# A change to a kernel

A Trainium2 kernel in Tile for eight cores. Each change is traced through the code before it is run; then its result is given, and at the end why.

## The inputs

From the reference program:

~~~python
kernel_name = 'mk_sandwich_d1_jaxref_r8_547120'
~~~

The reference program's inputs, by name, type and shape, before any split over the cores:

~~~text
L0_attn_hidden_states: bfloat16 [1, 1024, 512]
L0_attn_in_proj_w: bfloat16 [18560, 512]
L0_attn_conv_w: bfloat16 [10240, 1, 4]
L0_attn_conv_b: bfloat16 [10240]
L0_attn_dt_bias: bfloat16 [128]
L0_attn_A_log: bfloat16 [128]
L0_attn_D: bfloat16 [128]
L0_attn_norm_w: bfloat16 [8192]
L0_attn_out_proj_w: bfloat16 [512, 8192]
L0_ffn_w_gate: bfloat16 [1376, 512]
L0_ffn_w_up: bfloat16 [1376, 512]
L0_ffn_w_down: bfloat16 [512, 1376]
~~~

## The kernel

This version passes the check below.

~~~python
import numpy as np
import ml_dtypes
import concourse.tile as tile
import concourse.bass as bass
from concourse import mybir
BF = mybir.dt.bfloat16
F32 = mybir.dt.float32
I32 = mybir.dt.int32
AF = mybir.ActivationFunctionType
OP = mybir.AluOpType
ALL = [list(range(8))]
PSUM = bass.MemoryType.PSUM
EIGHT = ("core_a", "core_b", "hbm")
NC = 8
H = 16
EPS = 1e-5
MAGIC = 12582912.0
NI = 11
NDIAG = (2, 1)
EARLY = [0, 1, 2, 3]
POOLD = (1, 2, 3)
CT_ = 0.5 - 2.0 ** -17
def input_shard_spec():
    return {
        "L0_attn_dt_bias": (EIGHT,),
        "L0_attn_A_log": (EIGHT,),
        "L0_attn_D": (EIGHT,),
        "L0_attn_norm_w": (EIGHT,),
        "L0_attn_out_proj_w": (None, EIGHT),
        "L0_ffn_w_gate": (EIGHT, None),
        "L0_ffn_w_up": (EIGHT, None),
        "L0_ffn_w_down": (EIGHT, None),
    }
def _consts():
    ident = np.eye(128, dtype=np.float32)
    sel = np.zeros((128, 240), np.float32)
    for p in range(128):
        sel[p, 112 + p % 16] = 1.0
    mov = np.zeros((128, 4, 128), np.float32)
    vb = np.zeros((128, 4, 32), np.float32)
    for j in range(4):
        for s in range(3):
            vb[:, j, 12 + s] = 1.0
            for h in range(4):
                mov[32 * j + 4 * s + h, h, :] = 1.0
    pen_s = np.zeros((4, 32, 128), np.float32)
    pen_m = np.zeros((4, 32, 4, 128), np.float32)
    for b in range(32):
        for i in range(4):
            pen_s[:, b, 4 * b + i] = 2.0 ** (36 * i)
            if i < 3:
                pen_m[:, b, :, 4 * b + i] = -(2.0 ** (14 - 36 * (i + 1)))
        pen_m[:, b, :, 0:4 * b] = -(2.0 ** 17)
    cat = np.concatenate([ident, sel, pen_m.reshape(128, 512), vb.reshape(128, 128), pen_s.reshape(128, 128),
                          mov.reshape(128, 512)], axis=1)
    tri = np.triu(np.ones((128, 128), np.float32))
    return cat.astype(ml_dtypes.bfloat16), np.concatenate([tri, np.ones((128, 128), np.float32)], axis=1)
def kernel(tc, ins, outs):
    nc = tc.nc
    v, sc, gp, pe, sy = nc.vector, nc.scalar, nc.gpsimd, nc.tensor, nc.sync
    x_d = ins["L0_attn_hidden_states"]
    w_d = ins["L0_attn_in_proj_w"]
    cw_d = ins["L0_attn_conv_w"]
    cb_d = ins["L0_attn_conv_b"]
    out_d = outs[0]
    cbf, cf32 = _consts()
    cbf_d = nc.inline_tensor(cbf, name="cst_bf")
    cf_d = nc.inline_tensor(cf32, name="cst_f32")
    from contextlib import ExitStack
    with ExitStack() as es:
        P1 = es.enter_context(tc.tile_pool(name="one", bufs=1))
        PW = es.enter_context(tc.tile_pool(name="work", bufs=2))
        PX = es.enter_context(tc.tile_pool(name="px", bufs=5))
        PLm = es.enter_context(tc.tile_pool(name="plm", bufs=8))
        PM = es.enter_context(tc.tile_pool(name="pm", bufs=8, space=PSUM))
        ph1 = ExitStack()
        PB = ph1.enter_context(tc.tile_pool(name="ph1", bufs=1))
        PC = ph1.enter_context(tc.tile_pool(name="cacc", bufs=8))
        def mt():
            return PM.tile([128, 512], F32, name="m", tag="m")
        def tt():
            return mt()[:].bitcast(BF)
        pid = sy.partition_id()
        ET = mybir.EngineType
        ms = ExitStack()
        ms.enter_context(tc.manual_schedule())
        xo = PW.tile([128, 512], BF, name="xo", tag="z")
        sy.dma_start(out=xo[:], in_=x_d[0, :, :].rearrange("(h t) d -> h t d", h=2)[:, bass.ds(pid * 64, 64), :])
        cst = P1.tile([128, 1136], BF, name="cst")
        sc.dma_start(out=cst[:, 0:128], in_=cbf_d[:, 0:128])
        ident = cst[:, 0:128]
        sel = cst[:, 128:368]
        pen_m = cst[:, 368:880]
        vbc = cst[:, 880:1008]
        pen_s = cst[:, 1008:1136]
        sm = P1.tile([128, 3, 16], BF, name="sm")
        for i, n in enumerate(("dt_bias", "A_log", "D")):
            sc.dma_start(out=sm[:, i, :], in_=ins["L0_attn_" + n][:].unsqueeze(0).to_broadcast([128, 16]))
        sc.preload_act_table_set("natural_log_exp_and_others")
        sc.dma_start(out=cst[:, 128:1136], in_=cbf_d[:, 128:1136])
        apid = sc.partition_id()
        cwb = PB.tile([128, 10, 4], BF, name="cwb")
        cbb = PB.tile([128, 10], BF, name="cbb")
        for (j0, n, r0) in ((8, 1, apid * 128 + 8192), (9, 1, apid * 128 + 9216), (0, 8, apid * 1024)):
            sc.dma_start(out=cwb[:, j0:j0 + n, :], in_=cw_d[bass.ds(r0, 128 * n), :, :].rearrange("(t p) o k -> p t (o k)", p=128))
            sc.dma_start(out=cbb[:, j0:j0 + n], in_=cb_d[bass.ds(r0, 128 * n)].rearrange("(t p) -> p t", p=128))
        cf = P1.tile([128, 256], F32, name="cf")
        tri, ones = cf[:, 0:128], cf[:, 128:256]
        natw = P1.tile([128, 18, 512], BF, name="natw", tag="WgT")
        slot = [0]
        def load_w(row0, n):
            t = natw[:, slot[0]:slot[0] + 2, :]
            slot[0] += 2
            sy.dma_start(out=t[:, 0:n, :], in_=w_d[bass.ds(row0, 128 * n), :].rearrange("(t p) d -> p t d", p=128))
            return t
        nat = {}
        nat["bc"] = natw[:, 16:18, :]
        sy.dma_start(out=nat["bc"][:, 0, :], in_=w_d[bass.ds(pid * 128 + 16384, 128), :])
        sy.dma_start(out=nat["bc"][:, 1, :], in_=w_d[bass.ds(pid * 128 + 17408, 128), :])
        ndt = PW.tile([16, 512], BF, name="ndt", tag="xw")
        sy.dma_start(out=ndt[:], in_=w_d[bass.ds(pid * 16 + 18432, 16), :])
        nat["x0"] = load_w(pid * 1024 + 8192, 2)
        nat["x1"] = load_w(pid * 1024 + 8192 + 256, 2)
        nwb = PB.tile([128, 8], BF, name="nwb")
        def stats(src, n, nm):
            st = PW.tile([128, v.BN_STATS_DIM], F32, name="st" + nm, tag="st")
            mv = PW.tile([128, v.BN_AGGR_DIM], F32, name="mv" + nm, tag="mv")
            v.bn_stats(st[0:n, :], src)
            v.bn_aggr(mv[0:n, :], st[0:n, :])
            return mv
        mhalf = P1.tile([128, 1], F32, name="mhalf")
        v.memset(mhalf[:], -0.5)
        oneb = P1.tile([128, 1], BF, name="oneb")
        v.memset(oneb[:], 1.0)
        def rstd(out, var):
            v.tensor_scalar(out, var, EPS, None, OP.add)
            return gp.tensor_tensor(out, out, mhalf[0:out.shape[0], :], OP.pow)
        mv = stats(xo[:], 128, "a")
        rs = PW.tile([128, 1], F32, name="rs", tag="rs")
        first_pow = rstd(rs[:], mv[:, 1:2])
        ho = PW.tile([128, 512], BF, name="ho", tag="z")
        first_ho = v.tensor_scalar(ho[:], xo[:], mv[:, 0:1], rs[:], OP.subtract, OP.mult)
        pt = tt()
        for k in range(4):
            pe.transpose(pt[:, 128 * k:128 * k + 128], ho[:, 128 * k:128 * k + 128], ident)
        hTms = [PW.tile([128, 256], BF, name="hTm%d" % h, tag="xw") for h in range(2)]
        hTm = hTms[1]
        for h in range(2):
            first_hTm = v.tensor_copy(hTms[h][:].rearrange("p (k t) -> p k t", k=4),
                                      pt[:, 0:512].rearrange("p (k t) -> p k t", k=4)[:, :, 64 * h:64 * h + 64])
        hTs = [PB.tile([128, 8, 256], BF, name="hT%d" % h) for h in range(2)]
        with tc.collective(replica_groups=ALL, shared_outs=[t[:] for t in hTs], sems=2) as cc:
            incs_ = [cc.remote_dma_broadcast_einops(hTs[h][:], hTms[h][:], remote_sem=cc.sems[h],
                                                    repeat="R p f -> S p R f") for h in range(2)]
            for h in range(2):
                cc.wait_inc(cc.sems[h], incs_[h], acquire=[hTs[h][:]])
        hTv = [t[:].rearrange("p r (k t) -> p r k t", k=4) for t in hTs]
        gate_d = nc.dram_tensor("gate_d", [1, 1], BF)
        sy.dma_start(out=gate_d[:, :], in_=hTm[0:1, 0:1])
        nat["x2"] = load_w(pid * 1024 + 8192 + 512, 2)
        sy.dma_start(out=cf[:], in_=cf_d[:, :])
        nat["x3"] = load_w(pid * 1024 + 8192 + 768, 2)
        for i in range(4):
            nat["g%d" % i] = load_w(pid * 1024 + 256 * i, 2)
        sy.dma_start(out=nwb[:], in_=ins["L0_attn_norm_w"][:].rearrange("(t p) -> p t", p=128))
        cw = P1.tile([128, 10, 4], F32, name="cw")
        cb = P1.tile([128, 10], F32, name="cb")
        nw = P1.tile([128, 8], F32, name="nw")
        smf = P1.tile([128, 3, 16], F32, name="smf")
        DI = P1.tile([128, 16, 128], BF, name="DI")
        vbig = PB.tile([128, 8, 128], BF, name="vbig", tag="dg")
        Dl = P1.tile([128, 16], BF, name="Dl")
        sc.copy(smf[:], sm[:])
        gp.tensor_copy(vbig[:], vbc.unsqueeze(1).to_broadcast([128, 8, 128]))
        WT = PB.tile([128, 18, 4, 128], BF, name="WT")
        def wtrans(src, j, n, eng):
            p = tt()
            for t in range(n):
                for k in range(4):
                    pe.transpose(p[:, (t * 4 + k) * 128:(t * 4 + k + 1) * 128], src[:, t, 128 * k:128 * k + 128], ident)
            dst = WT[:, j:j + n, :, :].rearrange("p a k c -> p (a k c)")
            if eng:
                sc.copy(dst, p[:, 0:n * 512])
            else:
                v.tensor_copy(dst, p[:, 0:n * 512])
        def wx(i, eng):
            wtrans(nat["x%d" % i], 2 * i, 2, eng)
        def wg(i, eng):
            wtrans(nat["g%d" % i], 10 + 2 * i, 2, eng)
        xpre = PB.tile([128, 10, 516], BF, name="xpre")
        halo = PB.tile([128, 10, 3], BF, name="halo")
        v.memset(xpre[:, :, 0:3], 0.0)
        BT = PB.tile([128, 512], BF, name="BT")
        CT = P1.tile([128, 1024], BF, name="CT")
        Btok = P1.tile([128, 8, 128], BF, name="Btok")
        xtok = {}
        Gm = P1.tile([128, 8, 128], BF, name="Gm")
        acc = {}
        def proj(j, hf):
            ps = mt()
            for k in range(4):
                pe.matmul(ps[:], WT[:, j, k, :], hTv[hf][:, :, k, :], start=(k == 0), stop=(k == 3))
            return ps
        def UP(j, hf):
            ps = proj(j, hf)
            sc.copy(xpre[:, j, 3:515], ps[:])
        def UC(j, hf, part=(0, 4)):
            k0 = 0 if j >= 8 else NDIAG[hf]
            if part[0] == 0:
                if j >= 8:
                    acc[j, hf] = BT[:] if j == 8 else CT[:, 512 * hf:512 * hf + 512]
                else:
                    acc[j, hf] = PC.tile([128, 512], BF, name="ca", tag="ca")[:]
            a = acc[j, hf]
            for k in range(max(k0, part[0]), part[1]):
                if k == k0:
                    v.tensor_scalar(a, xpre[:, j, k:k + 512], cw[:, j, k:k + 1], cb[:, j:j + 1], OP.mult, OP.add)
                else:
                    v.scalar_tensor_tensor(a, xpre[:, j, k:k + 512], cw[:, j, k:k + 1], a, OP.mult, OP.add)
        WdtT = PB.tile([128, 4, 16], BF, name="WdtT")
        p = tt()
        for k in range(4):
            pe.transpose(p[:, 16 * k:16 * k + 16], ndt[:, 128 * k:128 * k + 128], ident[0:16, 0:16])
        v.tensor_copy(WdtT[:].rearrange("p k c -> p (k c)"), p[:, 0:64])
        wtrans(nat["bc"], 8, 2, 0)
        wx(0, 0)
        Aneg = P1.tile([128, 16], F32, name="Aneg")
        sc.activation(Aneg[:], smf[:, 1, :], AF.Exp)
        v.tensor_scalar(Aneg[:], Aneg[:], -1.0, None, OP.mult)
        wx(1, 1)
        def keep(k, src):
            junk = mt()
            w = src.shape[-1]
            for _ in range(k):
                pe.matmul(junk[:, 0:w], ident, src, start=True, stop=True)
        UP(8, 0)
        sc.copy(cw[:], cwb[:])
        sc.copy(cb[:], cbb[:])
        pd = mt()
        for c in range(NC):
            for k in range(4):
                for b in range(2):
                    pe.matmul(pd[64 * b:64 * b + 64, 16 * c:16 * c + 16], hTv[c // 4][:, 2 * (c % 4) + b, k, :],
                              WdtT[:, k, :], start=(k == 0), stop=(k == 3))
        def small(nm):
            return (P1 if nm in ("dec", "wdt") else PB).tile([128, 128], F32, name=nm)
        def c8(t):
            return t[:].rearrange("p (c h) -> p c h", c=8)
        dtr, dta, dtv, adt = small("dtr"), small("dta"), small("dtv"), small("adt")
        acs, tot, dec, wdt, vv = (small(n) for n in ("acs", "tot", "dec", "wdt", "vv"))
        v.tensor_tensor(c8(dtr), pd[:, 0:128].rearrange("p (c h) -> p c h", c=8),
                        smf[:, 0, :].unsqueeze(1).to_broadcast([128, 8, 16]), OP.add)
        v.tensor_copy(Dl[:], smf[:, 2, :])
        sc.activation(dta[:], dtr[:], AF.Abs)
        sc.activation(dta[:], dta[:], AF.Exp, scale=-1.0)
        sc.activation(dta[:], dta[:], AF.Ln, bias=1.0)
        v.scalar_tensor_tensor(dtv[:], dtr[:], 0.0, dta[:], OP.max, OP.add)
        v.tensor_tensor(c8(adt), c8(dtv), Aneg[:].unsqueeze(1).to_broadcast([128, 8, 16]), OP.mult)
        v.tensor_scalar(vv[:], dtv[:], 1e-30, None, OP.max)
        UP(9, 0)
        wx(2, 1)
        pa = mt()
        pe.matmul(pa[:, 0:128], tri, adt[:], start=True, stop=True)
        pe.matmul(pa[:, 128:256], ones, adt[:], start=True, stop=True)
        sc.activation(vv[:], vv[:], AF.Ln)
        stat = PB.tile([128, 8, 128], BF, name="stat")
        acs3 = PB.tile([128, 3, 128], BF, name="acs3")
        mov = P1.tile([128, 8, 512], BF, name="mov", tag="gate1")
        for j in range(4):
            sy.dma_start(out=mov[32 * j:32 * j + 12, :, :],
                         in_=cbf_d[32 * j:32 * j + 12, 1136:1648].unsqueeze(1).to_broadcast([12, 8, 512]))
        n1, n2 = [], []
        def FWL():
            for nm in ("L0_ffn_w_gate", "L0_ffn_w_up"):
                t = PW.tile([128, 2, 512], BF, name="n1", tag="cu")
                sy.dma_start(out=t[:, 0, :], in_=ins[nm][0:128, :])
                sy.dma_start(out=t[0:44, 1, :], in_=ins[nm][128:172, :])
                n1.append(t)
            t = PW.tile([64, 1376], BF, name="n2", tag="state")
            sy.dma_start(out=t[:], in_=ins["L0_ffn_w_down"][:, :])
            n2.append(t)
        def split(src, put, eng, nm, hook=None):
            cur = src
            for s in range(3):
                put(s, cur)
                if hook:
                    hook(s)
                if s < 2:
                    nb = PW.tile([128, 128], BF, name="nb", tag="nb") if nm == "a" else Btok[:, 7, :]
                    nr = PW.tile([128, 128], F32, name="nr", tag="nr") if nm == "a" else (dtr, dta)[s]
                    eng.tensor_copy(nb[:], cur[:])
                    eng.tensor_tensor(nr[:], cur[:], nb[:], OP.subtract)
                    cur = nr
        def put_v(s, cur):
            gp.tensor_copy(vbig[:].rearrange("p c (j r) -> p c j r", j=4)[:, :, :, 4 * s:4 * s + 4],
                          cur[:].rearrange("p (c j h) -> p c j h", c=8, j=4))
        def put_a(s, cur):
            v.tensor_copy(acs3[:, s, :].rearrange("p (j c h) -> p c j h", c=8, j=4),
                          cur[:].rearrange("p (c j h) -> p c j h", c=8, j=4))
        def fill(i):
            if i < 2:
                UP(i, 0)
                UC(8, 0, (i, i + 1))
        v.tensor_copy(acs[:], pa[:, 0:128])
        gp.tensor_tensor(vv[:], vv[:], acs[:], OP.subtract)
        split(acs, put_a, v, "a", fill)
        UP(2, 0)
        p = tt()
        for i in range(3):
            pe.transpose(p[:, 128 * i:128 * i + 128], acs3[:, i, :], ident)
        aT = PB.tile([128, 3, 128], BF, name="aT")
        v.tensor_copy(aT[:].rearrange("p s l -> p (s l)"), p[:, 0:384])
        aD = nc.dram_tensor("aD", [128, 3, 128], BF)
        sy.dma_start(out=aD[:, :, :], in_=aT[:])
        for j in range(4):
            sy.dma_start(out=mov[32 * j + 12:32 * j + 15, :, :].rearrange("s c (h l) -> s (c h) l", h=4),
                         in_=aD[32 * j:32 * j + 32, :, :].rearrange("a s l -> s a l"))
        FWL()
        split(vv, put_v, gp, "v")
        v.tensor_copy(tot[:], pa[:, 128:256])
        v.tensor_tensor(wdt[:], tot[:], acs[:], OP.subtract)
        ub = PB.tile([128, 128], BF, name="ub")
        sc.activation(ub[:], acs[:], AF.Exp)
        sc.activation(dec[:], tot[:], AF.Exp)
        sc.activation(wdt[:], wdt[:], AF.Exp)
        UC(8, 0, (2, 4))
        wx(3, 1)
        UP(3, 0)
        UC(9, 0, (0, 2))
        p = tt()
        for c in range(NC):
            pe.transpose(p[:, 128 * c:128 * c + 128], vbig[:, c, :], ident)
        v.tensor_copy(stat[:].rearrange("p c s -> p (c s)"), p[:])
        p = tt()
        pe.transpose(p[:, 0:128], ub[:], ident)
        uT = PB.tile([128, 128], BF, name="uT")
        v.tensor_copy(uT[:], p[:, 0:128])
        v.tensor_tensor(wdt[:], wdt[:], dtv[:], OP.mult)
        uD = nc.dram_tensor("uD", [128, 128], BF)
        sy.dma_start(out=uD[:, :], in_=uT[:])
        UP(4, 0)
        UC(9, 0, (2, 4))
        UP(5, 0)
        UC(0, 0)
        Ls = {}
        lastf = [None, None, None]
        manual = [True]
        def act(out, src, f):
            if lastf[0] != f:
                lastf[0], lastf[2] = f, lastf[1]
            if manual[0] or lastf[2] is None:
                lastf[1] = sc.activation(out, src, f)
            else:
                with tc.issue_after(lastf[2].ins):
                    lastf[1] = sc.activation(out, src, f)
        def exp_table():
            with tc.issue_after(lastf[1].ins):
                sc.preload_act_table_set("natural_log_exp_and_others")
        def decay(c):
            es_ = [mt() for _ in range(4)]
            Ls[c] = PLm.tile([128, 16, 128], BF, name="L", tag="L")
            for j, e in enumerate(es_):
                q = slice(32 * j, 32 * j + 32)
                pe.matmul(e[:], pen_s[q, :], pen_m[q, :], start=True, stop=False, tile_position=(32 * j, 0))
            for j, e in enumerate(es_):
                pe.matmul(e[:], stat[32 * j:32 * j + 15, c, :], mov[32 * j:32 * j + 15, c, :],
                          start=False, stop=True, tile_position=(32 * j, 0))
            for j, e in enumerate(es_):
                act(Ls[c][:, 4 * j:4 * j + 4, :].rearrange("p h l -> p (h l)"), e[:], AF.Exp)
        gp.tensor_tensor(DI[:], ident.unsqueeze(1).to_broadcast([128, 16, 128]),
                         Dl[:].unsqueeze(2).to_broadcast([128, 16, 128]), OP.mult)
        mx = max(NDIAG)
        dg = PB.tile([128, 8, mx, 128], BF, name="dg", tag="dg")
        gp.tensor_tensor(dg[:], ident.unsqueeze(1).unsqueeze(1).to_broadcast([128, 8, mx, 128]),
                         cw[:, 0:8, 0:mx].unsqueeze(3).to_broadcast([128, 8, mx, 128]), OP.mult)
        def silu(out, src):
            return act(out, src, AF.Silu)
        def BCa(hf):
            o = 512 * hf
            silu(BT[:], BT[:])
            silu(CT[:, o:o + 512], CT[:, o:o + 512])
        def BC(hf):
            BCa(hf)
            BCb(hf)
        def BCb(hf):
            o = 512 * hf
            p = tt()
            for c in range(4):
                pe.transpose(p[:, 128 * c:128 * c + 128], BT[:, 128 * c:128 * c + 128], ident)
            v.tensor_copy(Btok[:, 4 * hf:4 * hf + 4, :].rearrange("p c s -> p (c s)"), p[:, 0:512])
            pg = mt()
            for c in range(4):
                q = o + 128 * c
                pe.matmul(pg[:, 128 * c:128 * c + 128], BT[:, 128 * c:128 * c + 128], CT[:, q:q + 128], start=True, stop=True)
            v.tensor_copy(Gm[:, 4 * hf:4 * hf + 4, :].rearrange("p c s -> p (c s)"), pg[:])
        def XT(c):
            hf, o = c // 4, 128 * (c % 4)
            nd = NDIAG[hf]
            xtok[c] = PX.tile([128, 1024], BF, name="xt", tag="xt")
            for g in range(2):
                ps = mt()
                for jj in range(4):
                    j = 4 * g + jj
                    q = slice(128 * jj, 128 * jj + 128)
                    pe.matmul(ps[:, q], acc[j, hf][:, 128 * (c % 4):128 * (c % 4) + 128], ident, start=True, stop=(nd == 0))
                    for k in range(nd):
                        pe.matmul(ps[:, q], xpre[:, j, o + k:o + k + 128], dg[:, j, k, :], start=False, stop=(k == nd - 1))
                silu(xtok[c][:, 512 * g:512 * g + 512], ps[:])
        gates = [None, None]
        def GT(j, hf):
            if gates[hf] is None:
                gates[hf] = P1.tile([128, 8, 512], BF, name="gate%d" % hf, tag="gate%d" % hf)
            ps = proj(10 + j, hf)
            silu(gates[hf][:, j, :], ps[:])
        WoT = P1.tile([128, 8, 512], BF, name="WoT")
        won = []
        wonb = P1.tile([128, 8, 512], BF, name="wonb", tag="gate0")
        def WOL():
            for i in range(4):
                won.append(wonb[:, 2 * i:2 * i + 2, :])
                sy.dma_start(out=won[i].rearrange("p a b -> p (a b)"), in_=ins["L0_attn_out_proj_w"][128 * i:128 * i + 128, :])
        def WO(jj):
            p = tt()
            for a in range(2):
                j = 2 * jj + a
                for i in range(4):
                    pe.transpose(p[:, (4 * a + i) * 128:(4 * a + i + 1) * 128],
                                 won[i].rearrange("p a b -> p (a b)")[:, 128 * j:128 * j + 128], ident)
            for a in range(2):
                j = 2 * jj + a
                v.tensor_scalar(WoT[:, j, :], p[:, 512 * a:512 * a + 512], nw[:, j:j + 1], None, OP.mult)
        recv = [P1.tile([128, 514], BF, name="recv%d" % c) for c in range(NC)]
        cus, states, zs, sqs = {}, {}, {}, {}
        def h64(ap):
            return ap.rearrange("p (h e) -> p h e", e=64)
        def CL(c):
            cus[c] = PW.tile([128, 16, 128], BF, name="cu", tag="cu")
            sy.dma_start(out=cus[c][:].rearrange("p h l -> p (h l)"),
                         in_=uD[16 * c:16 * c + 16, :].rearrange("h l -> (h l)").unsqueeze(0).to_broadcast([128, 2048]))
        def ML(c):
            M = Ls[c]
            v.tensor_tensor(M[:], M[:], Gm[:, c, :].unsqueeze(1).to_broadcast([128, 16, 128]), OP.mult)
        def MD(c):
            gp.tensor_tensor(Ls[c][:], Ls[c][:], DI[:], OP.add)
        def MU(c):
            if c > 0:
                cu = cus[c]
                v.tensor_tensor(cu[:], cu[:], CT[:, 128 * c:128 * c + 128].unsqueeze(1).to_broadcast([128, 16, 128]), OP.mult)
        def MC(c):
            ML(c)
            MU(c)
        xws, sds = {}, {}
        def SA(c):
            xws[c] = PW.tile([128, 1024], BF, name="xw", tag="xw")
            gp.tensor_tensor(h64(xws[c][:]), h64(xtok[c][:]),
                             wdt[:, 16 * c:16 * c + 16].unsqueeze(2).to_broadcast([128, 16, 64]), OP.mult)
        def SD(c):
            sds[c] = P1.tile([128, 1024], BF, name="sd", tag="sd")
            gp.tensor_tensor(h64(sds[c][:]), h64(states[c - 1][:]),
                             dec[:, 16 * c:16 * c + 16].unsqueeze(2).to_broadcast([128, 16, 64]), OP.mult)
        def SB(c):
            new = PW.tile([128, 1024], BF, name="state", tag="state")
            for g in range(2):
                s5 = slice(512 * g, 512 * g + 512)
                pS = mt()
                pe.matmul(pS[:], Btok[:, c, :], xws[c][:, s5], start=True, stop=True)
                if c > 0:
                    v.tensor_tensor(new[:, s5], pS[:], sds[c][:, s5], OP.add)
                else:
                    v.tensor_copy(new[:, s5], pS[:])
            states[c] = new
        def Y(c):
            hf, cq = c // 4, c % 4
            M = Ls[c]
            z = PW.tile([128, 8, 128], BF, name="z", tag="z")
            sq = P1.tile([128, 8, 128], BF, name="sq", tag="sq")
            zs[c], sqs[c] = z, sq
            for g in range(2):
                py = mt()
                for jj in range(4):
                    for b in range(2):
                        h = 8 * g + 2 * jj + b
                        o = py[64 * b:64 * b + 64, 128 * jj:128 * jj + 128]
                        xh = xtok[c][:, 64 * h:64 * h + 64]
                        pe.matmul(o, xh, M[:, h, :], start=True, stop=False)
                        if c not in POOLD:
                            pe.matmul(o, xh, DI[:, h, :], start=False, stop=(c == 0))
                        if c > 0:
                            pe.matmul(o, states[c - 1][:, 64 * h:64 * h + 64], cus[c][:, h, :], start=False, stop=True)
                v.tensor_tensor(z[:, 4 * g:4 * g + 4, :], py[:].rearrange("p (j l) -> p j l", j=4),
                                gates[hf][:, 4 * g:4 * g + 4, 128 * cq:128 * cq + 128], OP.mult)
                sc.activation(sq[:, 4 * g:4 * g + 4, :].rearrange("p j l -> p (j l)"), py[:], AF.Square)
        def OPJ(c):
            z, sq = zs[c], sqs[c]
            ob, os = mt(), mt()
            last = c == NC - 1
            outs_ = ((ob, 0, 288), (mt(), 288, 512)) if last else ((ob, 0, 512),)
            def part(j):
                for o, a, b in outs_:
                    pe.matmul(o[:, a:b], z[:, j, :], WoT[:, j, a:b], start=(j == 0), stop=(j == 7))
            for j in range(7):
                part(j)
            for j in range(8):
                pe.matmul(os[:, 0:1], sq[:, j, :], oneb[:], start=(j == 0), stop=(j == 7))
            part(7)
            snd = PW.tile([128, 514], BF, name="snd", tag="snd")
            if c == NC - 1:
                sc.copy(snd[:, 0:288], ob[:, 0:288])
            else:
                sc.copy(snd[:, 0:512], ob[:])
            v.tensor_scalar(snd[:, 512:513], os[:, 0:1], EPS / 8192.0, None, OP.mult)
            v.scalar_tensor_tensor(snd[:, 513:514], os[:, 0:1], EPS / 8192.0, snd[:, 512:513], OP.mult, OP.subtract)
            if c == NC - 1:
                v.tensor_copy(snd[:, 288:512], outs_[1][0][:, 288:512])
            with tc.collective(replica_groups=ALL, shared_outs=[recv[c][:]], sems=1) as cc:
                inc = cc.remote_dma_broadcast_einops(recv[c][:], snd[:], remote_sem=cc.sems[0],
                                                     rearrange="R (S t) e -> S (R t) e")
                cc.wait_inc(cc.sems[0], inc, acquire=[recv[c][:]])
        WgTp = P1.tile([128, 8 * 1376 + 32], BF, name="WgT", tag="WgT")
        WgT = WgTp[:, 0:8 * 1376].rearrange("p (a r c) -> p a r c", a=8, r=8)
        WdT = P1.tile([128, NI, 8, 64], BF, name="WdT")
        wgs = [P1.tile([128, 4, 172], BF, name="wgs%d" % a, tag=("sd", "sq")[a]) for a in range(2)]
        wds = PW.tile([128, NI, 64], BF, name="wds", tag="z")
        def FW(a):
            p = tt()
            if a < 2:
                for k in range(4):
                    pe.transpose(p[:, 172 * k:172 * k + 128], n1[a][:, 0, 128 * k:128 * k + 128], ident)
                    pe.transpose(p[:, 172 * k + 128:172 * k + 172], n1[a][0:44, 1, 128 * k:128 * k + 128], ident[0:44, 0:44])
                v.tensor_copy(wgs[a][:].rearrange("p k c -> p (k c)"), p[:, 0:688])
            else:
                v.memset(wds[96:128, 10, :], 0.0)
                for i in range(NI):
                    w = 128 if i < 10 else 96
                    src = n2[0][:, 128 * i:128 * i + w]
                    pe.transpose(p[0:w, 64 * i:64 * i + 64], src, ident[0:64, 0:64])
                v.tensor_scalar(wds[:, 0:10, :].rearrange("p i c -> p (i c)"), p[:, 0:640], 128.0, None, OP.mult)
                v.tensor_scalar(wds[0:96, 10, :], p[0:96, 640:704], 128.0, None, OP.mult)
        def FWX():
            with tc.collective(replica_groups=ALL, shared_outs=[WgTp[:, 0:8 * 1376], WdT[:]], sems=3) as cc:
                for i, (o, w) in enumerate(((WgT[:, 0:4, :, :], wgs[0]), (WgT[:, 4:8, :, :], wgs[1]), (WdT[:], wds))):
                    n = cc.remote_dma_broadcast_einops(o, w[:], remote_sem=cc.sems[i], repeat="R p a c -> S p a R c")
                    cc.wait_inc(cc.sems[i], n, acquire=[o])
        def pad():
            v.memset(WgTp[:, 8 * 1376:8 * 1376 + 32], 0.0)
        def halo_out():
            gp.tensor_copy(halo[:], xpre[:, :, 512:515])
            gp.tensor_copy(xpre[:, :, 0:3], halo[:])
        UP(6, 0)
        decay(0)
        UC(1, 0)
        WOL()
        wg(0, 1)
        UC(2, 0)
        UP(7, 0)
        wg(1, 1)
        UC(3, 0)
        sc.copy(nw[:], nwb[:])
        wg(2, 1)
        UC(4, 0)
        decay(1)
        BCa(0)
        UC(5, 0)
        UC(6, 0)
        UC(7, 0)
        FW(0)
        keep(4, WT[:, 0, :, :].rearrange("p k c -> p (k c)"))
        FW(1)
        FW(2)
        ms.close()
        ms.enter_context(tc.manual_schedule(engines={ET.Pool, ET.SP}))
        manual[0] = False
        pad()
        CL(1)
        CL(2)
        XT(0)
        BCb(0)
        SA(0)
        FWX()
        MC(0)
        XT(1)
        wg(3, 1)
        SA(1)
        WO(0)
        WO(1)
        WO(2)
        WO(3)
        GT(0, 0)
        GT(1, 0)
        SB(0)
        SD(1)
        XT(2)
        SA(2)
        GT(2, 0)
        MC(1)
        XT(3)
        halo_out()
        MD(1)
        UP(8, 1)
        SB(1)
        UP(9, 1)
        GT(3, 0)
        UC(8, 1)
        GT(4, 0)
        GT(5, 0)
        UC(9, 1)
        GT(6, 0)
        GT(7, 0)
        BCa(1)
        exp_table()
        Y(0)
        SD(2)
        SB(2)
        SA(3)
        UP(0, 1)
        BCb(1)
        decay(2)
        OPJ(0)
        UP(1, 1)
        UC(0, 1)
        Y(1)
        CL(3)
        decay(3)
        MC(2)
        MD(2)
        UP(2, 1)
        SD(3)
        SB(3)
        UC(1, 1)
        OPJ(1)
        decay(4)
        UP(3, 1)
        MC(3)
        MD(3)
        UC(2, 1)
        UP(4, 1)
        decay(5)
        Y(2)
        CL(4)
        UP(5, 1)
        UC(3, 1)
        UP(6, 1)
        decay(6)
        OPJ(2)
        UC(4, 1)
        Y(3)
        CL(5)
        SD(4)
        UP(7, 1)
        UC(5, 1)
        decay(7)
        OPJ(3)
        UC(6, 1)
        GT(0, 1)
        GT(1, 1)
        ms.close()
        ms.enter_context(tc.manual_schedule())
        manual[0] = True
        LATE = [c for c in range(NC) if c not in EARLY]
        NE = len(EARLY)
        hold = [PLm.tile([128, 1024], F32, name="hold%d" % i, tag="L") for i in range(4)]
        xr = hold[3][:].bitcast(BF).rearrange("p (a b) -> p a b", a=4)
        PLs = []
        qf = P1.tile([128, 8], F32, name="qf")
        def warm(k):
            junk = mt()
            for _ in range(k):
                pe.matmul(junk[:], ident, WoT[:, 0, :], start=True, stop=True)
        def tail(cs, xres, nm):
            n = 16 * len(cs)
            po = mt()
            pq = mt()
            def reduce(i0, i1):
                for t, w0, w in ((po, 0, 512), (pq, 512, 2)):
                    for i in range(i0, i1):
                        st = sel[:, 112 - 16 * i:112 - 16 * i + n]
                        pe.matmul(t[0:n, 0:w], st, recv[cs[i]][:, w0:w0 + w], start=(i == 0), stop=(i == len(cs) - 1))
            early = nm == "e"
            if early:
                reduce(0, len(cs))
            else:
                reduce(0, len(cs) - 1)
                yield
                reduce(len(cs) - 1, len(cs))
            q = qf[:, 4 * (not early):4 * (not early) + 2]
            sc.activation(q[0:n, :], pq[0:n, 0:2], AF.Copy, bias=EPS * EPS / 2.0)
            yield
            st1 = PW.tile([128, v.BN_STATS_DIM], F32, name="sto" + nm, tag="st")
            mv = PW.tile([128, v.BN_AGGR_DIM], F32, name="mvo" + nm, tag="mv")
            v.bn_stats(st1[0:n, :], po[0:n, :])
            if not early:
                yield
            v.bn_aggr(mv[0:n, :], st1[0:n, :])
            f = qf[:, 4 * (not early) + 2:4 * (not early) + 3]
            v.scalar_tensor_tensor(f[0:n, :], q[0:n, 0:1], q[0:n, 1:2], mv[0:n, 1:2], OP.add, OP.add)
            gp.tensor_tensor(f[0:n, :], f[0:n, :], mhalf[0:n, :], OP.pow)
            x1 = hold[0][:, 0:512] if early else PLs[0].tile([128, 512], F32, name="x1" + nm)[:]
            v.tensor_scalar(x1[0:n, :], po[0:n, :], mv[0:n, 0:1], None, OP.subtract)
            yield
            v.scalar_tensor_tensor(x1[0:n, :], x1[0:n, :], f[0:n, :], xres, OP.mult, OP.add)
            yield
            mv2 = stats(x1[0:n, :], n, "p" + nm)
            r2 = qf[:, 4 * (not early) + 3:4 * (not early) + 4]
            rstd(r2[0:n, :], mv2[0:n, 1:2])
            yield
            h2 = hold[1][:, 0:256].bitcast(BF) if early else PLs[0].tile([128, 512], BF, name="h2" + nm)[:]
            v.tensor_scalar(h2[0:n, :], x1[0:n, :], mv2[0:n, 0:1], r2[0:n, :], OP.subtract, OP.mult)
            yield
            p = tt()
            for k in range(4):
                pe.transpose(p[:, n * k:n * k + n], h2[0:n, 128 * k:128 * k + 128], ident[0:n, 0:n])
            yield
            hT2 = (hold[2][:, 0:2 * n].bitcast(BF) if early else PLs[0].tile([128, 4 * n], BF, name="hT2" + nm)[:])
            v.tensor_copy(hT2, p[:, 0:4 * n])
            hT2 = hT2.rearrange("p (k t) -> p k t", k=4)
            yield
            PL = PLs[0]
            iq = PL.tile([128, NI, n], BF, name="iq" + nm)
            step = 4
            signed = (2,) if early else (1, 2)
            grp = [(i0, min(step, NI - i0)) for i0 in range(0, NI, step)]
            T = {}
            def part_a(g):
                i0, ni = grp[g]
                w = ni * n
                pgt, put = mt(), mt()
                for (ps, a) in ((pgt, 0), (put, 4)):
                    for i in range(ni):
                        for k in range(4):
                            w0 = 1376 * (a + k) + 128 * (i0 + i)
                            pe.matmul(ps[:, n * i:n * i + n], WgTp[:, w0:w0 + 128],
                                      hT2[:, k, :], start=(k == 0), stop=(k == 3))
                sg = PL.tile([128, step * n], F32, name="sg%d" % g + nm)[:, 0:w]
                cl = PL.tile([128, step * n], F32, name="cl%d" % g + nm)[:, 0:w]
                it = cl.bitcast(I32)
                T[g] = (sg, cl, it, put[:, 0:w], iq[:, i0:i0 + ni, :].rearrange("p i t -> p (i t)"))
                sc.activation(sg, pgt[:, 0:w], AF.Silu, scale=1.0 / 128.0)
            def mul(g):
                sg, cl, it, up, _ = T[g]
                v.tensor_tensor(sg, sg, up, OP.mult)
                if g in signed:
                    sc.activation(cl, sg, AF.Sign)
            def clip(g):
                sg, cl, it, up, _ = T[g]
                v.tensor_scalar(cl, sg, -CT_, CT_, OP.max, OP.min)
            def shift(g):
                sg, cl, it, up, _ = T[g]
                if g in signed:
                    v.scalar_tensor_tensor(it, cl, -CT_, sg, OP.mult, OP.add)
                else:
                    v.tensor_tensor(it, sg, cl, OP.subtract)
            def clamp(g):
                sg, cl, it, up, o = T[g]
                v.tensor_scalar(o, it, -128.0, 127.0, OP.max, OP.min)
            def down(i0, i1):
                for i in range(i0, i1):
                    w = WdT[:, i, :, :].rearrange("p r c -> p (r c)")
                    for b in range(4):
                        pe.matmul(pdn[:, n * b:n * b + n], w[:, 128 * b:128 * b + 128], iq[:, i, :],
                                  start=(i == 0 and b == 0), stop=(i == NI - 1 and b == 3))
            if early:
                part_a(0)
                mul(0)
                part_a(1)
                clip(0)
                shift(0)
                mul(1)
                clamp(0)
                clip(1)
                shift(1)
                yield
                part_a(2)
                yield
                clamp(1)
                pdn = mt()
                down(0, 8)
                warm(8)
                yield
                mul(2)
                yield
                shift(2)
                clamp(2)
                down(8, NI)
                yield
            else:
                part_a(0)
                yield
                part_a(1)
                yield
                mul(0)
                clip(0)
                yield
                part_a(2)
                yield
                shift(0)
                clamp(0)
                mul(1)
                yield
                mul(2)
                yield
                shift(1)
                clamp(1)
                shift(2)
                clamp(2)
                yield
                pdn = mt()
                down(0, NI)
                yield
            cl = PL.tile([128, 4 * n], F32, name="cl" + nm)
            it = cl[:].bitcast(I32)
            dT = PL.tile([128, 4, n], BF, name="dT" + nm)
            yo = PL.tile([n, 512], BF, name="yo" + nm)
            r3 = PL.tile([128, 4], F32, name="r3" + nm)
            rr, nmean, ss = (r3[0:n, i:i + 1] for i in range(3))
            dn = PL.tile([128, 512], F32, name="dn" + nm)
            def back():
                pT = tt()
                for b in range(4):
                    pe.transpose(pT[0:n, 128 * b:128 * b + 128], dT[:, b, :], ident)
                return pT[0:n, 0:512]
            dTf = dT[:].rearrange("p b t -> p (b t)")
            if early:
                sc.activation(cl[:], pdn[:, 0:4 * n], AF.Sign)
                yield
                v.scalar_tensor_tensor(it, cl[:], -CT_, pdn[:, 0:4 * n], OP.mult, OP.add)
                yield
                v.tensor_scalar(dTf, it, -128.0, 127.0, OP.max, OP.min)
                yield
                pT = back()
                yield
                sc.activation(dn[0:n, :], pT, AF.Copy, accum_out=ss)
                yield
                v.tensor_scalar(nmean, ss, -1.0 / 512.0, None, OP.mult)
                yield
                sc.activation(dn[0:n, :], pT, AF.Square, bias=nmean, accum_out=ss)
                yield
                v.tensor_scalar(rr, ss, 1.0 / 512.0, EPS, OP.mult, OP.add)
                gp.tensor_tensor(rr, rr, mhalf[0:n, :], OP.pow)
                yield
                sc.activation(dn[0:n, :], pT, AF.Identity, bias=nmean)
                yield
                v.scalar_tensor_tensor(yo[:], dn[0:n, :], rr, x1[0:n, :], OP.mult, OP.add)
            else:
                v.tensor_scalar(cl[:], pdn[:, 0:4 * n], -CT_, CT_, OP.max, OP.min)
                v.tensor_tensor(it, pdn[:, 0:4 * n], cl[:], OP.subtract)
                yield
                v.tensor_scalar(dTf, it, -128.0, 127.0, OP.max, OP.min)
                pT = back()
                mv3 = stats(pT, n, "d" + nm)
                rstd(rr, mv3[0:n, 1:2])
                v.tensor_scalar(dn[0:n, :], pT, mv3[0:n, 0:1], None, OP.subtract)
                yield
                v.scalar_tensor_tensor(yo[:], dn[0:n, :], rr, x1[0:n, :], OP.mult, OP.add)
            yos.append(yo)
            yield
        yos = []
        def finish():
            n = [16 * len(EARLY), 16 * len(LATE)]
            plan = [(0, 0, n[0], EARLY, PL.tile([n[0], 8, 512], BF, name="fine"))]
            finl = PL.tile([n[1], 8, 512], BF, name="finl")
            for i, c in enumerate(LATE):
                plan.append((1, 16 * i, 16 * i + 16, [c], finl[16 * i:16 * i + 16]))
            with tc.collective(replica_groups=ALL, shared_outs=[p[-1][:] for p in plan], sems=len(plan)) as cc:
                incs = []
                for i, (w, r0, r1, _, t) in enumerate(plan):
                    if i == 1:
                        run(L_, 3)
                    incs.append(cc.remote_dma_broadcast_einops(t[:], yos[w][r0:r1, :], remote_sem=cc.sems[i],
                                                               repeat="R p f -> S p R f"))
                for i, (_, _, _, _, t) in enumerate(plan):
                    cc.wait_inc(cc.sems[i], incs[i], acquire=[t[:]])
            for p_, (_, _, _, cs, t) in enumerate(plan):
                for i, c in enumerate(cs):
                    (sy, sc)[p_ % 2].dma_start(
                        out=out_d[0, 128 * c:128 * c + 128, :].rearrange("(r t) d -> t r d", r=8),
                        in_=t[16 * i:16 * i + 16, :, :])
        def run(g, k):
            for _ in range(k):
                if next(g, 0) == 0:
                    return False
            return True
        for c in range(NC):
            i, r = (0, 16 * c) if c < NE else (1, 16 * (c - NE))
            sy.dma_start(out=xr[r:r + 16, i, :], in_=x_d[0, bass.ds(pid * 16 + 128 * c, 16), :])
        E_ = tail(EARLY, xr[0:16 * NE, 0, :], "e")
        L_ = tail(LATE, xr[0:128 - 16 * NE, 1, :], "l")
        UC(7, 1)
        XT(4)
        SA(4)
        ML(4)
        MU(4)
        ML(5)
        GT(2, 1)
        XT(5)
        SA(5)
        ML(6)
        GT(3, 1)
        GT(4, 1)
        SB(4)
        SD(5)
        MU(5)
        run(E_, 1)
        GT(5, 1)
        run(E_, 1)
        XT(6)
        SA(6)
        run(E_, 1)
        GT(6, 1)
        run(E_, 1)
        ML(7)
        GT(7, 1)
        Y(4)
        CL(6)
        SB(5)
        SD(6)
        XT(7)
        ph1.close()
        PLs.append(es.enter_context(tc.tile_pool(name="tail", bufs=1, reuse_waits="tile")))
        PL = PLs[0]
        Y(5)
        CL(7)
        MU(6)
        SB(6)
        OPJ(4)
        MU(7)
        Y(6)
        run(E_, 1)
        OPJ(5)
        run(E_, 1)
        Y(7)
        run(E_, 1)
        OPJ(6)
        OPJ(7)
        run(E_, 1)
        run(L_, 1)
        run(L_, 1)
        run(E_, 1)
        run(L_, 1)
        run(E_, 1)
        run(L_, 1)
        run(E_, 1)
        run(L_, 1)
        run(L_, 1)
        run(E_, 1)
        run(L_, 1)
        run(L_, 1)
        run(E_, 1)
        run(L_, 1)
        run(E_, 1)
        run(E_, 1)
        run(L_, 1)
        run(E_, 1)
        run(E_, 1)
        run(L_, 1)
        run(L_, 1)
        run(E_, 1)
        run(E_, 1)
        run(L_, 1)
        run(L_, 1)
        run(E_, 1)
        run(L_, 1)
        run(L_, 1)
        run(E_, 1)
        run(L_, 1)
        run(E_, 1)
        finish()
        ms.close()
~~~

## The check

Each version is built for the chip and then run in the instruction-level simulator with its race detector on. The run must end, and the outputs must be finite and agree with the reference within bounds. A version can fail by a data race, a semaphore race, a deadlock, NaN or inf, wrong values, a read of memory that it has not written, or a refusal by the build. The simulator fills memory that was never written with NaN and refuses most reads of bytes that still belong to an earlier tile. Tile gives a tile its slot at its first write; tiles of one tag take their slots in the order in which the code first writes them, while other ready work may be reordered; a deadlock over slots is found when the kernel is built.

## Change 1, to the kernel above

~~~diff
--- before.py
+++ after.py
@@ -224,6 +224,8 @@
         v.tensor_copy(WdtT[:].rearrange("p k c -> p (k c)"), p[:, 0:64])
         wtrans(nat["bc"], 8, 2, 0)
         wx(0, 0)
+        v.tensor_copy(cw[:, 8:10, :], cwb[:, 8:10, :])
+        v.tensor_copy(cb[:, 8:10], cbb[:, 8:10])
         Aneg = P1.tile([128, 16], F32, name="Aneg")
         sc.activation(Aneg[:], smf[:, 1, :], AF.Exp)
         v.tensor_scalar(Aneg[:], Aneg[:], -1.0, None, OP.mult)
@@ -234,30 +236,32 @@
             for _ in range(k):
                 pe.matmul(junk[:, 0:w], ident, src, start=True, stop=True)
         UP(8, 0)
-        sc.copy(cw[:], cwb[:])
-        sc.copy(cb[:], cbb[:])
         pd = mt()
         for c in range(NC):
             for k in range(4):
-                for b in range(2):
-                    pe.matmul(pd[64 * b:64 * b + 64, 16 * c:16 * c + 16], hTv[c // 4][:, 2 * (c % 4) + b, k, :],
-                              WdtT[:, k, :], start=(k == 0), stop=(k == 3))
+                pe.matmul(pd[:, 16 * c:16 * c + 16], hTv[c // 4][:, 2 * (c % 4):2 * (c % 4) + 2, k, :],
+                          WdtT[:, k, :], start=(k == 0), stop=(k == 3))
         def small(nm):
             return (P1 if nm in ("dec", "wdt") else PB).tile([128, 128], F32, name=nm)
         def c8(t):
             return t[:].rearrange("p (c h) -> p c h", c=8)
         dtr, dta, dtv, adt = small("dtr"), small("dta"), small("dtv"), small("adt")
         acs, tot, dec, wdt, vv = (small(n) for n in ("acs", "tot", "dec", "wdt", "vv"))
+        UC(8, 0, (0, 1))
         v.tensor_tensor(c8(dtr), pd[:, 0:128].rearrange("p (c h) -> p c h", c=8),
                         smf[:, 0, :].unsqueeze(1).to_broadcast([128, 8, 16]), OP.add)
         v.tensor_copy(Dl[:], smf[:, 2, :])
+        UC(8, 0, (1, 2))
         sc.activation(dta[:], dtr[:], AF.Abs)
         sc.activation(dta[:], dta[:], AF.Exp, scale=-1.0)
         sc.activation(dta[:], dta[:], AF.Ln, bias=1.0)
         v.scalar_tensor_tensor(dtv[:], dtr[:], 0.0, dta[:], OP.max, OP.add)
         v.tensor_tensor(c8(adt), c8(dtv), Aneg[:].unsqueeze(1).to_broadcast([128, 8, 16]), OP.mult)
         v.tensor_scalar(vv[:], dtv[:], 1e-30, None, OP.max)
+        UC(8, 0, (2, 3))
         UP(9, 0)
+        sc.copy(cw[:, 0:8, :], cwb[:, 0:8, :])
+        sc.copy(cb[:, 0:8], cbb[:, 0:8])
         wx(2, 1)
         pa = mt()
         pe.matmul(pa[:, 0:128], tri, adt[:], start=True, stop=True)
@@ -300,7 +304,7 @@
         def fill(i):
             if i < 2:
                 UP(i, 0)
-                UC(8, 0, (i, i + 1))
+                UC(8 + i, 0, (3 - 3 * i, 4 - 3 * i))
         v.tensor_copy(acs[:], pa[:, 0:128])
         gp.tensor_tensor(vv[:], vv[:], acs[:], OP.subtract)
         split(acs, put_a, v, "a", fill)
@@ -323,10 +327,10 @@
         sc.activation(ub[:], acs[:], AF.Exp)
         sc.activation(dec[:], tot[:], AF.Exp)
         sc.activation(wdt[:], wdt[:], AF.Exp)
-        UC(8, 0, (2, 4))
+        UC(9, 0, (1, 3))
         wx(3, 1)
         UP(3, 0)
-        UC(9, 0, (0, 2))
+        UC(9, 0, (3, 4))
         p = tt()
         for c in range(NC):
             pe.transpose(p[:, 128 * c:128 * c + 128], vbig[:, c, :], ident)
@@ -339,7 +343,6 @@
         uD = nc.dram_tensor("uD", [128, 128], BF)
         sy.dma_start(out=uD[:, :], in_=uT[:])
         UP(4, 0)
-        UC(9, 0, (2, 4))
         UP(5, 0)
         UC(0, 0)
         Ls = {}
~~~

### Trace

1. The diff, hunk by hunk.
 - Hunk 1: after `wx(0, 0)`, two Vector copies fill `cw[:, 8:10, :]` and `cb[:, 8:10]` from `cwb`/`cbb`.
 - Hunk 2a: the two full Scalar copies of `cw` and `cb` after `UP(8, 0)` go.
 - Hunk 2b: the `b` loop of the `pd` matmuls goes; the stationary operand becomes `hTv[c // 4][:, 2*(c%4):2*(c%4)+2, k, :]` and the output `pd[:, 16c:16c+16]`.
 - Hunk 2c: `UC(8, 0)` taps 0, 1, 2 are placed among the dt work; Scalar copies of `cw[:, 0:8, :]` and `cb[:, 0:8]` follow `UP(9, 0)`.
 - Hunk 3: `fill(i)` calls `UC(8 + i, 0, (3 - 3*i, 4 - 3*i))`.
 - Hunk 4: `UC(8, 0, (2, 4))` becomes `UC(9, 0, (1, 3))`, and `UC(9, 0, (0, 2))` becomes `(3, 4)`.
 - Hunk 5: `UC(9, 0, (2, 4))` goes.

2. Who writes `cwb[:, 8:10]` before the new Vector copy reads it? The Scalar-queue loop over `((8, 1, ...), (9, 1, ...), (0, 8, ...))` loads columns 8 and 9 first, then 0..7, each with its `cbb` piece. These DMAs are issued well before `wx(0, 0)` and wait on nothing from Vector. The copy's shapes are [128,2,4] and [128,2], bf16 to fp32, SBUF to SBUF, legal on Vector. `cw` and `cb` are allocated above (`cw = P1.tile([128, 10, 4], F32, name="cw")`), so the names exist. The bytes exist under that name before the read, and Tile derives the DMA wait from the access.

3. Do the two partial writes of `cw` cover and not collide? Per partition a row is 10*4*4 = 160 bytes. Vector writes bytes 128..159, Scalar 0..127. For `cb`, 40 bytes: Vector 32..39, Scalar 0..31. Together they cover every byte the old copies wrote, with no overlap, so there is nothing to order between the two writers.

4. Is any read of `cw[:, 0:8]` now ahead of its later Scalar write? The first reader in code order is `UC(0, 0)`, after `UP(5, 0)`. The next is the Pool multiply into `dg` with `cw[:, 0:8, 0:mx]`, after the definition of `decay`. Both follow `UP(9, 0)`. The moved `UC(8, ...)` and `UC(9, ...)` calls read only rows 8 and 9. No read precedes its writer.

5. `pd` by hand. `hTv[hf]` views [128, 8, 256] as r, k, t with steps 256, 64, 1. For c=0, k=0: r 0..1, t 0..63, giving [128, 2, 64], 128 stationary columns with steps 256 and 1. Output partition m = 64*r_local + t. The old code put r = 2*(c%4)+b on partitions 64b..64b+63, the same place. c=3 uses r 6..7 of half 0; c=4 uses r 0..1 of half 1; c=7 uses r 6..7 of half 1, the last rows. Moving operand `WdtT[:, k, :]` is [128,16]; output [128,16]. Indices and values match the old form.

6. Can a start flag damage a neighbouring group in `pd`? Each c runs k = 0..3 before the next c, and k=0 clears the written-bits over the bank on all four quadrants. By the PSUM rules in the Trainium skill's "PSUM — Partial Sum Buffer" page, bits are cleared and data is kept. When c=1 starts, c=0's four matmuls are already issued, and TensorE matmuls complete in program order. No open group remains to lose its sum. Output width is 16 fp32 columns in one bank, and the last ends at column 128.

7. Is a stationary operand with two free dims legal? The DoubleRow form uses a [K,2,N] pattern. The Trainium skill's "SBUF — State Buffer" page describes operands as a start address with step/count pairs, partitions from dim 0 alone, and lists TensorE's stationary operand among those run with a later stepped dim. Here dim 0 is the 128 partitions, and the step of 256 elements stays inside the 2048-element row. The largest offset in the row is 7*256 + 3*64 + 63 = 2047. Nothing printed refuses it, though any builder check on stationary dims is not printed; this remains the least certain place.

8. Tap order for `UC(8, 0)`. `UP(8, 0)` fills `xpre[:, 8, 3:515]`, and the earlier memset fills columns 0..2. Tap 0 has `part[0] == 0`, so it sets `acc[8, 0] = BT[:]` and uses `tensor_scalar`, a full write of 512 columns. Taps 1 and 2 accumulate. `fill(0)` gives (3, 4), tap 3. Four taps, each once. The reader `silu(BT[:], BT[:])` in `BCa(0)` is much later. Tap k reads `xpre[:, 8, k:k+512]`, at most up to column 515 exclusive, which is written.

9. Tap order for `UC(9, 0)`. `fill(1)` gives (0, 1): tap 0 sets `acc[9, 0] = CT[:, 0:512]`. Then (1, 3) gives taps 1 and 2, and (3, 4) gives tap 3. `fill(2)` does nothing. `UP(9, 0)` precedes all of them. The removed call's taps 2 and 3 are thus done, and nothing runs twice. Tap 0's scalars `cw[:, 9, 0:1]` and `cb[:, 9:10]` come from step 2's Vector copies. A same-engine read after write is not ordered by the drain alone, but Tile tracks it and emits the wait; the block is not a critical section.

10. Does the Vector queue now wait in a ring? Vector at `UC(8, 0, (0, 1))` waits for Scalar's copy in `UP(8, 0)`. Scalar before that has the `smf` copy, `Exp` on `Aneg`, and the `wx(1, 1)` copy. The last needs TensorE transposes, `nat["x1"]` and a PSUM slot. Scalar's `Abs` comes after `UP(8, 0)` and waits for Vector's `dtr`, which follows tap 0. The arrows run one way. Tap 2 stands after the `vv` max and before `pa` is consumed, needing only older work.

11. PSUM tag "m" with 8 slots: the sequence of `mt()` calls is unchanged. `pd` is held until `dtr`, and no slot release is needed before that. `UP(9, 0)`, `wx(2, 1)` and `pa` take their slots as before. Scalar's two new copies sit after `UP(9, 0)`'s copy, and their `cwb[:, 0:8]` load was issued on the same queue long before. No slot circle arises.

12. Reuse in `split`. The "v" call writes `dtr`, `dta` and `Btok[:, 7, :]` on Pool. The moved taps touch `BT`, `CT`, `xpre`, `cw` and `cb` only. No shared bytes are added.

13. Weighing: every moved tap runs once, on written data, and the new matmul gives the same 128 rows. No step ended in a fault. The riskiest new access is the two-dim stationary `[:, 2 * (c % 4):2 * (c % 4) + 2, k, :]`, supported by the (r, k, t) layout of `hTv` and the operand form in step 7. The forecast is a pass, with a build refusal as the main residual risk.

Verdict before the run: it passes the check (chance of passing: 83 in 100).

### Result

The version was refused by the build.

~~~text
AssertionError: matmul: the stationary operand (lhsT) lowers to [[2048, 128], [256, 2], [1, 64]], which must be a [K, M] pattern with exactly one free dimension (got 3 dims including the partition dim); slice or rearrange lhsT so its free dims merge (the compiler back end: "RHS AP can only have one free dimension")
~~~

## Trying a fix

The build refuses the stationary operand of the new `pd` matmul. In `hTv` the steps of r, k and t are 256, 64 and 1. The slice `2 * (c % 4):2 * (c % 4) + 2` at fixed `k` therefore lowers to [[2048, 128], [256, 2], [1, 64]]: 128 partitions, then two free dims. They merge only if the outer step is 64, but it is 256, because the four `k` blocks of one r lie between. Step 7 named the place but judged it legal. The change's removal of the `b` loop set this off. A repair has to give each matmul one contiguous run of 64 stationary columns. Restoring the loop does so; a merged operand would need `hT` in another order, which the broadcast and `proj` share. The rest of the change can stay.

~~~diff
--- before.py
+++ after.py
@@ -240,6 +240,7 @@
         for c in range(NC):
             for k in range(4):
-                pe.matmul(pd[:, 16 * c:16 * c + 16], hTv[c // 4][:, 2 * (c % 4):2 * (c % 4) + 2, k, :],
-                          WdtT[:, k, :], start=(k == 0), stop=(k == 3))
+                for b in range(2):
+                    pe.matmul(pd[64 * b:64 * b + 64, 16 * c:16 * c + 16], hTv[c // 4][:, 2 * (c % 4) + b, k, :],
+                              WdtT[:, k, :], start=(k == 0), stop=(k == 3))
         def small(nm):
             return (P1 if nm in ("dec", "wdt") else PB).tile([128, 128], F32, name=nm)
~~~

With r an index, each stationary operand is [[2048, 128], [1, 64]], the form the passing kernel used. The two values of `b` write different quadrants, so their start flags do not disturb each other. The PSUM tile sequence is unchanged. What remains untested is the moved taps and the split copies of `cw` and `cb`. Each tap still runs once, in order, after its writers, and both copies cover all ten rows, so a hidden second fault is unlikely. Chance of passing: 94 in 100.

The patched version passed the check.

The pass confirms that the single-index slices lower acceptably, and that the moved taps and split `cw`/`cb` copies hold together with them; the patched version was not run on a chip. It cures the fault, gives up the fused `pd` matmul (64 instead of 32) and adds no waits. "has to give each matmul one contiguous run of 64 stationary columns" is too narrow: one free dimension suffices, so a reordered copy of `hTs` was another way.

## Why change 1 failed

The deciding rule comes from the build's own message: a matmul's stationary operand may have one free dimension besides its partitions, and neighbouring dims count as one when they merge. Before the change the integer index `2 * (c % 4) + b` dropped the r dimension, so each stationary slice kept only t. The `b` loop protected these lines in that way, and the patch puts it back.

On a chip. The build refuses this version, so no program exists and nothing reaches a chip.

The trace in hindsight. Step 7 went wrong. It asked the right question, "Is a stationary operand with two free dims legal?", and had the steps 256 and 1 in hand from step 5, but rested on "Nothing printed refuses it", while admitting that a builder check on stationary dims was not printed. Its first support does not carry over: the [K,2,N] pattern belongs to FP8 DoubleRow, and this is a plain bf16 matmul. Its second, the stationary reads with a later stepped dim on the Trainium skill's "SBUF — State Buffer" page, shows what the silicon does with such a pattern, which is a different question from what the builder accepts for `lhsT`.

The printed code gave a signal: the old form issued two 64-column matmuls per `k`, and other stationary operands, such as `WT[:, j, k, :]`, `ident` and `xtok[c][:, 64 * h:64 * h + 64]`, each keep one contiguous free dim. Testing for a merge would have shown that the new operand is of another kind. Step 13 named this access as the riskiest, then leaned on step 7. The patched version keeps the edits cleared in steps 2 to 4 and 8 to 12.

To carry over. When a change fuses matmuls by widening the stationary slice over another axis, work out the slice's steps and check that its free dims merge into one: the outer step must equal the inner count times the inner step. Evidence about DoubleRow or other operand forms does not show that a plain `lhsT` may keep two free dims.
